# Rework of the start-up sequence that interleaves weight preparation with the first row-pairs of the first feed-forward layer

A Trainium2 kernel in Tile, reviewed for correctness before it was run.

## The reference

~~~python
import numpy as np
import jax
import jax.numpy as jnp
def _softmax(x, axis=-1):
    return jax.nn.softmax(x, axis=axis)
def _gelu(x):
    return jax.nn.gelu(x, approximate=True)
def _silu(x):
    return jax.nn.silu(x)
def _sigmoid(x):
    return jax.nn.sigmoid(x)
def _layernorm(x, axis=-1, eps=1e-05):
    m = jnp.mean(x, axis=axis, keepdims=True)
    v = jnp.var(x, axis=axis, keepdims=True)
    return (x - m) / jnp.sqrt(v + eps)
def _scatter_add(tgt, idx, src, axis=0):
    return tgt.at[idx].add(src)
def _segment_sum(src, seg, n):
    return jax.ops.segment_sum(src, seg, n)
kernel_name = 'mk_macaron_d1_jaxref_r4_75b678'
def setup_inputs(seed: int=0):
    np.random.seed(seed)
    _w = jnp.asarray
    def _L0_attn_setup():
        import jax, jax.numpy as jnp
        import numpy as np
        D_MODEL = 256
        D_K = 256
        B = 4
        T = 512
        key = jax.random.key(seed)
        k_x, k_q, k_k, k_v = jax.random.split(key, 4)
        s = 1.0 / np.sqrt(D_MODEL)
        return {'x': jax.random.normal(k_x, (B, T, D_MODEL), dtype=jnp.float32), 'Wq': jax.random.normal(k_q, (D_MODEL, D_K), dtype=jnp.float32) * s, 'Wk': jax.random.normal(k_k, (D_MODEL, D_K), dtype=jnp.float32) * s, 'Wv': jax.random.normal(k_v, (D_MODEL, D_K), dtype=jnp.float32) * s}
    _L0_attn_in = _L0_attn_setup()
    def _L0_ffn_setup():
        import jax, jax.numpy as jnp
        import numpy as np
        BLOCK = 16
        _GRID = jnp.array([0.0, 0.5, 1.0, 1.5, 2.0, 3.0, 4.0, 6.0], dtype=jnp.float32)
        _MID = jnp.array([0.25, 0.75, 1.25, 1.75, 2.5, 3.5, 5.0], dtype=jnp.float32)
        def fp4_quant_dequant(x):
            shape = x.shape
            xb = x.reshape(shape[:-1] + (shape[-1] // BLOCK, BLOCK))
            scale = jnp.max(jnp.abs(xb), axis=-1, keepdims=True) / 6.0
            scale = jnp.maximum(scale, jnp.float32(1e-12))
            xn = xb / scale
            idx = jnp.searchsorted(_MID, jnp.abs(xn))
            q = _GRID[idx] * jnp.sign(xn) * scale
            return q.reshape(shape)
        def fp4_linear(x, w):
            xq = fp4_quant_dequant(x)
            wq = fp4_quant_dequant(w)
            return jnp.einsum('bsk,nk->bsn', xq, wq)
        key = jax.random.key(seed)
        k1, k2, k3, k4 = jax.random.split(key, 4)
        H, I = (256, 704)
        x = jax.random.normal(k1, (4, 1024, H), dtype=jnp.float32)
        w_gate = jax.random.normal(k2, (I, H), dtype=jnp.float32) * 0.02
        w_up = jax.random.normal(k3, (I, H), dtype=jnp.float32) * 0.02
        w_down = jax.random.normal(k4, (H, I), dtype=jnp.float32) * 0.02
        return {'x': x, 'w_gate': w_gate, 'w_up': w_up, 'w_down': w_down}
    _L0_ffn_in = _L0_ffn_setup()
    _d = {'L0_attn_x': _L0_attn_in['x'], 'L0_attn_Wq': _L0_attn_in['Wq'], 'L0_attn_Wk': _L0_attn_in['Wk'], 'L0_attn_Wv': _L0_attn_in['Wv'], 'L0_ffn_w_gate': _L0_ffn_in['w_gate'], 'L0_ffn_w_up': _L0_ffn_in['w_up'], 'L0_ffn_w_down': _L0_ffn_in['w_down']}
    _x0 = _d['L0_attn_x']
    _d['L0_attn_x'] = jax.random.normal(jax.random.fold_in(jax.random.key(seed), 1), (4, 2048, 256), dtype=_x0.dtype)
    del _x0
    return _d
def reference(L0_attn_x, L0_attn_Wq, L0_attn_Wk, L0_attn_Wv, L0_ffn_w_gate, L0_ffn_w_up, L0_ffn_w_down):
    def _L0_attn_ref(x, Wq, Wk, Wv):
        import jax, jax.numpy as jnp
        import numpy as np
        D_MODEL = 256
        D_K = 256
        B = 4
        T = 512
        Q = jnp.einsum('btd,dk->btk', x, Wq)
        K = jnp.einsum('btd,dk->btk', x, Wk)
        V = jnp.einsum('btd,dk->btk', x, Wv)
        scale = 1.0 / jnp.sqrt(jnp.asarray(D_K, dtype=x.dtype))
        scores = jnp.einsum('bqk,bsk->bqs', Q, K) * scale
        t = scores.shape[1]
        causal = jnp.triu(jnp.ones((t, t), dtype=bool), k=1)
        scores = jnp.where(causal[None, :, :], jnp.asarray(-jnp.inf, dtype=scores.dtype), scores)
        weights = jax.nn.softmax(scores, axis=-1)
        return jnp.einsum('bqs,bsk->bqk', weights, V)
    def _L0_ffn_ref(x, w_gate, w_up, w_down):
        import jax, jax.numpy as jnp
        import numpy as np
        BLOCK = 16
        _GRID = jnp.array([0.0, 0.5, 1.0, 1.5, 2.0, 3.0, 4.0, 6.0], dtype=jnp.float32)
        _MID = jnp.array([0.25, 0.75, 1.25, 1.75, 2.5, 3.5, 5.0], dtype=jnp.float32)
        def fp4_quant_dequant(x):
            shape = x.shape
            xb = x.reshape(shape[:-1] + (shape[-1] // BLOCK, BLOCK))
            scale = jnp.max(jnp.abs(xb), axis=-1, keepdims=True) / 6.0
            scale = jnp.maximum(scale, jnp.float32(1e-12))
            xn = xb / scale
            idx = jnp.searchsorted(_MID, jnp.abs(xn))
            q = _GRID[idx] * jnp.sign(xn) * scale
            return q.reshape(shape)
        def fp4_linear(x, w):
            xq = fp4_quant_dequant(x)
            wq = fp4_quant_dequant(w)
            return jnp.einsum('bsk,nk->bsn', xq, wq)
        gate = fp4_linear(x, w_gate)
        y = fp4_linear(x, w_up)
        h = jax.nn.silu(gate) * y
        return fp4_linear(h, w_down)
    x = L0_attn_x
    x = x + 0.5 * _L0_ffn_ref(_layernorm(x, axis=-1), L0_ffn_w_gate, L0_ffn_w_up, L0_ffn_w_down)
    x = x + _L0_attn_ref(_layernorm(x, axis=-1), L0_attn_Wq, L0_attn_Wk, L0_attn_Wv)
    x = x + 0.5 * _L0_ffn_ref(_layernorm(x, axis=-1), L0_ffn_w_gate, L0_ffn_w_up, L0_ffn_w_down)
    return x
_drawn_inputs = setup_inputs
def setup_inputs(seed=0):
    import zlib
    import numpy as np
    out = dict(_drawn_inputs(seed))
    spreads = {}
    factors = {}
    for name, (base, spread) in spreads.items():
        noise = np.random.default_rng([zlib.crc32(name.encode()), seed]).standard_normal(out[name].shape)
        drawn = base * np.exp(spread * noise) if base else spread * noise
        out[name] = jnp.asarray(drawn.astype(out[name].dtype))
    for name, factor in factors.items():
        out[name] = (out[name] * factor).astype(out[name].dtype)
    return out
~~~

## The kernel before

This version read memory that it had not written, or went out of bounds:

~~~text
RuntimeError: Attempt to read data for sbuf tensor kd_75 (id: 18) accessed memory that's uninitialized
~~~

~~~python
from contextlib import ExitStack
import concourse.bass as bass
import concourse.tile as tile
from concourse import bass_isa, mybir
from concourse._compat import with_exitstack
F32 = mybir.dt.float32
F16 = mybir.dt.float16
BF16 = mybir.dt.bfloat16
I32 = mybir.dt.int32
U16 = mybir.dt.uint16
AF = mybir.ActivationFunctionType
ALU = mybir.AluOpType
AX = mybir.AxisListType
PSUM = bass.MemoryType.PSUM
P = 128
D = 256
DF = 704
BLK = 16
XB = D // BLK
HB = DF // BLK
UH = DF // 2
G = 512
TPG = G // P
PPG = G // (2 * P)
NKD = 17
PB = 8
FILL = 1
DOWN = 2.0**-14
NUDGE = 1.0 + 3.0 * 2.0**-10
ROUND = 1.5 * 2.0**32
UPB = 1.0 + 2.0**-22
FIX = 1.0 - 2.0**-21
C6 = UPB / 6.0
CLAMP = 1e-12 * UPB
EXPO = 0x7F800000
LN2 = 0.6931471805599453
def upper(ap):
    return ap.bitcast(BF16).rearrange("p (n two) -> p n two", two=2)[:, :, 1]
@with_exitstack
def macaron(ctx: ExitStack, tc: tile.TileContext, x, wqT, wkT, wv, wgu, wdn, out):
    nc = tc.nc
    V, S, T, GP, SY = nc.vector, nc.scalar, nc.tensor, nc.gpsimd, nc.sync
    B, N, _ = x.shape
    NG = N // G
    NPR = N // (2 * P)
    const = ctx.enter_context(tc.tile_pool(name="const", bufs=1))
    wguT = const.tile([P, 2, 2, 2 * DF], F16, name="wguT")
    wdT = const.tile([P, 2, NKD, P], F16, name="wdT")
    a16 = const.tile([P, 2, 2, D], F16, name="a16")
    wv16 = const.tile([P, 2, 2, D], F16, name="wv16")
    mask = const.tile([P, P], F32, name="mask")
    mhalf = const.tile([P, 2], F32, name="mhalf")
    GP.memset(mhalf, -0.5)
    GP.memset(mask, 0.0)
    GP.affine_select(
        out=mask, in_=mask, pattern=[[-1, P]], compare_op=ALU.is_ge, fill=-3.0e38,
        base=0, channel_multiplier=1,
    )
    MX_G, MX_U, MX_D, MX_V, MX_A = range(5)
    mx = const.tile([P, 5], F32, name="mx")
    ma = const.tile([P, 5], F32, name="ma")
    eb = const.tile([P, 5], F32, name="eb")
    cw = const.tile([P, 5], F32, name="cw")
    cgu = const.tile([P, 2], F32, name="cgu")
    icu = const.tile([P, 1], F32, name="icu")
    kd = const.tile([P, 1], F32, name="kd")
    ksc = const.tile([P, 2], F32, name="ksc")
    kv = const.tile([P, 1], F32, name="kv")
    def quads(lo, hi):
        while lo < hi:
            c, p0 = divmod(lo, P)
            p1 = min(p0 + {0: 128, 32: 32, 64: 64, 96: 32}[p0], p0 + hi - lo)
            yield c, p0, p1
            lo += p1 - p0
    xp = ctx.enter_context(tc.tile_pool(name="xp", bufs=2))
    fx = ctx.enter_context(tc.tile_pool(name="fx", bufs=2))
    fh = ctx.enter_context(tc.tile_pool(name="fh", bufs=2))
    sm = ctx.enter_context(tc.tile_pool(name="sm", bufs=4))
    ps_gu = ctx.enter_context(tc.tile_pool(name="ps_gu", bufs=2, space=PSUM))
    ps_sc = ctx.enter_context(tc.tile_pool(name="ps_sc", bufs=2, space=PSUM))
    ps_o = ctx.enter_context(tc.tile_pool(name="ps_o", bufs=2, space=PSUM))
    wstack = ExitStack()
    wp = wstack.enter_context(tc.tile_pool(name="wprep", bufs=1))
    gu = wp.tile([P, 11, D], F32, name="gu")
    dn = wp.tile([P, 2, DF], F32, name="dn")
    qt = wp.tile([P, 2, D], F32, name="qt")
    kt = wp.tile([P, 2, D], F32, name="kt")
    vt = wp.tile([P, 2, D], F32, name="vt")
    gbm = wp.tile([P, 11, XB], F32, name="gbm")
    dbm = wp.tile([P, 2, HB], F32, name="dbm")
    gparts = [slice(0, 3), slice(3, 6), slice(6, 9), slice(9, 11)]
    own = const.tile([P, 2, 11], F32, name="own")
    GP.memset(own, 0.0)
    for r0 in range(0, 2 * DF, UH):
        for c, p0, p1 in quads(r0, r0 + UH):
            GP.memset(own[p0:p1, (r0 // UH) % 2, c : c + 1], 1.0)
    def load_gu():
        for c in gparts:
            SY.dma_start(gu[:, c, :], wgu.rearrange("(c p) d -> p c d", p=P)[:, c, :])
    def load_rest():
        SY.dma_start(dn, wdn.rearrange("(c p) d -> p c d", p=P))
        for t, w in ((qt, wqT), (kt, wkT), (vt, wv)):
            SY.dma_start(t, w.rearrange("(c p) d -> p c d", p=P))
    def norms(k, floor):
        GP.partition_all_reduce(ma[:, k], mx[:, k], P, bass_isa.ReduceOp.max)
        V.tensor_scalar(ma[:, k], ma[:, k], floor, None, ALU.max)
        V.tensor_scalar(eb[:, k].bitcast(I32), ma[:, k].bitcast(I32), EXPO, None, ALU.bitwise_and)
        V.tensor_scalar(cw[:, k].bitcast(I32), eb[:, k].bitcast(I32), EXPO, None, ALU.bitwise_xor)
    def block_max(bm, w, nb):
        V.tensor_reduce(
            bm, w.rearrange("p r (k b) -> p r b k", b=nb), AX.X, ALU.max, apply_absolute_value=True
        )
    def quantise(w, bm, rsc, nr, nb, parts, dst, done):
        sx = wp.tile([P, nr, nb], F32, name=f"wsx{nb}")
        inv = wp.tile([P, nr, nb], F32, name=f"winv{nb}")
        f = wp.tile([P, nr, nb * BLK], F16, name=f"wf{nb}")
        V.tensor_scalar(sx, bm, C6, CLAMP, ALU.mult, ALU.max)
        for r in parts:
            V.reciprocal(inv[:, r, :], sx[:, r, :])
            n = r.stop - r.start
            rk = lambda ap: ap[:, r, :].rearrange("p r (k b) -> p r k b", b=nb)
            flat = lambda ap: ap[:, r, :].rearrange("p r n -> p (r n)")
            bc = lambda ap: ap[:, r, None, :].to_broadcast([P, n, BLK, nb])
            V.tensor_tensor(rk(w), rk(w), bc(inv), ALU.mult)
            S.activation(flat(f), upper(flat(w)), AF.Copy, scale=DOWN * NUDGE)
            fr = flat(f).bitcast(U16)
            V.tensor_scalar(fr, fr, ROUND, ROUND, ALU.add, ALU.subtract)
        V.tensor_tensor(sx, sx, rsc, ALU.mult)
        V.tensor_scalar(sx, sx, 2.0**24, None, ALU.mult)
        for r in parts:
            n = r.stop - r.start
            rk = lambda ap: ap[:, r, :].rearrange("p r (k b) -> p r k b", b=nb)
            bc = lambda ap: ap[:, r, None, :].to_broadcast([P, n, BLK, nb])
            V.tensor_tensor(rk(w), rk(f), bc(sx), ALU.mult)
            S.copy(dst[:, r, 0, :], w[:, r, :])
            ins = V.tensor_tensor(dst[:, r, 1, :], w[:, r, :], dst[:, r, 0, :], ALU.subtract)
            done(r)
        return ins
    def prepare_gu():
        rmx = wp.tile([P, 2, 11], F32, name="rmx")
        for c in gparts:
            block_max(gbm[:, c, :], gu[:, c, :], XB)
        V.tensor_reduce(rmx[:, 1, :], gbm, AX.X, ALU.max)
        V.tensor_tensor(rmx[:, 0, :], rmx[:, 1, :], own[:, 0, :], ALU.mult)
        V.tensor_tensor(rmx[:, 1, :], rmx[:, 1, :], own[:, 1, :], ALU.mult)
        V.tensor_reduce(mx[:, 0:2], rmx, AX.X, ALU.max)
        norms(slice(MX_G, MX_U + 1), 6.0 * CLAMP)
        V.tensor_scalar(cgu, eb[:, 0:2], 2.0**-20 * FIX, None, ALU.mult)
        V.reciprocal(icu, cgu[:, 1:2])
        V.tensor_scalar(icu, icu, CLAMP, None, ALU.mult)
        rsc = wp.tile([P, 11], F32, name="rsc")
        V.tensor_scalar(rsc, own[:, 1, :], cw[:, 1:2], None, ALU.mult)
        V.scalar_tensor_tensor(rsc, own[:, 0, :], cw[:, 0:1], rsc, ALU.mult, ALU.add)
        gn = wp.tile([P, 11, 2, D], F16, name="gn")
        def done(r):
            for c in range(r.start, r.stop):
                SY.dma_start_transpose(
                    wguT[:, :, :, c * P : (c + 1) * P].rearrange("p a b t -> p (a b) t"),
                    gn[:, c, :, :].rearrange("p a d -> p (a d)"),
                )
        return quantise(gu, gbm, rsc[:, :, None].to_broadcast([P, 11, XB]), 11, XB, gparts, gn, done)
    def prepare_dn():
        block_max(dbm, dn, HB)
        V.tensor_reduce(mx[:, MX_D : MX_D + 1], dbm, AX.XY, ALU.max)
        norms(slice(MX_D, MX_D + 1), 6.0 * CLAMP)
        V.tensor_tensor(kd, cgu[:, 1:2], eb[:, MX_D : MX_D + 1], ALU.mult)
        V.tensor_scalar(kd, kd, 2.0**-21 * FIX, None, ALU.mult)
        dq = wp.tile([P, 2, 2, DF], F16, name="dq")
        tail = DF - 5 * P
        def done(r):
            m = r.start
            de = wp.tile([P, 2, P], F16, name="de", bufs=2)
            for a in range(2):
                S.copy(de[:, a, :tail], dq[:, m, a, 5 * P :])
                S.copy(de[:, a, tail:], dq[:, m, a, : P - tail])
            SY.dma_start_transpose(wdT[:, m, 0:5, :], dq[:, m, 0, : 5 * P])
            SY.dma_start_transpose(wdT[:, m, 5:10, :], dq[:, m, 1, : 5 * P])
            SY.dma_start_transpose(wdT[:, m, 10:12, :], de.rearrange("p a t -> p (a t)"))
            SY.dma_start_transpose(wdT[:, m, 12:17, :], dq[:, m, 0, P - tail :])
        rsc = cw[:, MX_D : MX_D + 1, None].to_broadcast([P, 2, HB])
        quantise(dn, dbm, rsc, 2, HB, [slice(0, 1), slice(1, 2)], dq, done)
    def prepare_attn():
        at = wp.tile([P, 2, D], F32, name="at")
        for m in range(2):
            pa = ps_o.tile([P, 512], F32, name="po")
            for c in range(2):
                T.matmul(pa[:, :D], qt[:, c, m * P : (m + 1) * P], kt[:, c, :], start=c == 0, stop=c == 1)
            S.copy(at[:, m, :], pa[:, :D])
        V.tensor_reduce(mx[:, MX_V : MX_V + 1], vt, AX.XY, ALU.max, apply_absolute_value=True)
        V.tensor_reduce(mx[:, MX_A : MX_A + 1], at, AX.XY, ALU.max, apply_absolute_value=True)
        norms(slice(MX_V, MX_A + 1), 1e-30)
        V.tensor_scalar(ksc[:, 0:1], eb[:, MX_A : MX_A + 1], 2.0**-21, None, ALU.mult)
        V.tensor_scalar(ksc[:, 1:2], eb[:, MX_A : MX_A + 1], -(2.0**-21), None, ALU.mult)
        V.tensor_scalar(kv, eb[:, MX_V : MX_V + 1], 2.0**-6, None, ALU.mult)
        c13 = wp.tile([P, 2], F32, name="c13")
        V.tensor_scalar(c13, cw[:, MX_V : MX_A + 1], 2.0**12, None, ALU.mult)
        for w16, w, k in ((wv16, vt, 0), (a16, at, 1)):
            S.activation(w16[:, 0, :, :], w, AF.Copy, scale=c13[:, k : k + 1])
            V.scalar_tensor_tensor(w16[:, 1, :, :], w, c13[:, k : k + 1], w16[:, 0, :, :], ALU.mult, ALU.subtract)
    def layernorm(xt, sums, pre):
        nm = sm.tile([P, 2], F32, name=f"{pre}nm")
        sq = sm.tile([P, 2], F32, name=f"{pre}sq")
        xc = fx.tile([P, 2, D], F32, name="xc", bufs=4)
        junk = fx.tile([P, D], BF16, name=f"{pre}junk", bufs=1)
        S.activation(nm, sums, AF.Copy, scale=-1.0 / D)
        for j in range(2):
            S.activation(xc[:, j, :], xt[:, j, :], AF.Identity, bias=nm[:, j : j + 1])
            S.activation(junk, xc[:, j, :], AF.Square, accum_out=sq[:, j : j + 1])
        ve = sm.tile([P, 2], F32, name=f"{pre}ve")
        rs = sm.tile([P, 2], F32, name=f"{pre}rs")
        r2 = sm.tile([P, 2], F32, name=f"{pre}r2")
        GP.tensor_scalar(ve, sq, 1.0 / D, 1e-5, ALU.mult, ALU.add)
        GP.tensor_tensor(rs, ve, mhalf, ALU.pow)
        GP.tensor_tensor(r2, rs, rs, ALU.mult)
        GP.tensor_tensor(r2, r2, ve, ALU.mult)
        GP.tensor_scalar(r2, r2, -0.5, 1.5, ALU.mult, ALU.add)
        GP.tensor_tensor(rs, rs, r2, ALU.mult)
        return xc, rs
    def ffn_x(xc, rs):
        bm = sm.tile([P, 2, XB], F32, name="xbm")
        V.tensor_reduce(
            bm, xc.rearrange("p j (k b) -> p j b k", b=XB), AX.X, ALU.max, apply_absolute_value=True
        )
        sx = sm.tile([P, 2, XB], F32, name="xs")
        inv = sm.tile([P, 2, XB], F32, name="xinv")
        sh = sm.tile([P, 2, XB], BF16, name="xsh")
        sl = sm.tile([P, 2, XB], F16, name="xsl")
        rb = rs[:, :, None].to_broadcast([P, 2, XB])
        V.tensor_tensor(sx, bm, rb, ALU.mult)
        V.tensor_scalar(sx, sx, C6, CLAMP, ALU.mult, ALU.max)
        V.reciprocal(inv, sx)
        V.tensor_tensor(inv, inv, rb, ALU.mult)
        S.activation(sh, sx, AF.Copy, scale=2.0**23)
        V.scalar_tensor_tensor(sl, sx, 2.0**23, sh, ALU.mult, ALU.subtract)
        xk = xc.rearrange("p j (k b) -> p j k b", b=XB)
        V.tensor_tensor(xk, xk, inv[:, :, None, :].to_broadcast([P, 2, BLK, XB]), ALU.mult)
        f = fx.tile([P, 2, D], F16, name="xf")
        fl = f.rearrange("p j d -> p (j d)")
        S.activation(fl, upper(xc.rearrange("p j d -> p (j d)")), AF.Copy, scale=DOWN * NUDGE)
        V.tensor_scalar(fl.bitcast(U16), fl.bitcast(U16), ROUND, ROUND, ALU.add, ALU.subtract)
        q = fx.tile([P, 2, 2, BLK, XB], F16, name="xq", bufs=1)
        gk = f.rearrange("p j (k b) -> p j k b", b=XB)
        for a, sc in ((0, sh), (1, sl)):
            V.tensor_tensor(q[:, :, a], gk, sc[:, :, None, :].to_broadcast([P, 2, BLK, XB]), ALU.mult)
        qT = fx.tile([P, 8, P], F16, name="xqT")
        SY.dma_start_transpose(qT, q.rearrange("p j h k b -> p (j h k b)"))
        return qT
    def ffn_gu(qT):
        h = fh.tile([P, 2, DF], F32, name="h")
        for j in range(2):
            for u in range(2):
                pu = ps_gu.tile([P, 2, 512], F32, name="pu")
                for s in range(2):
                    c0 = (2 * u + s) * UH
                    for c in range(2):
                        for a in range(2):
                            T.matmul(
                                pu[:, s, :UH], qT[:, 4 * j + c, :], wguT[:, a, c, c0 : c0 + UH],
                                start=c == 0 and a == 0, stop=False,
                            )
                    for c in range(2):
                        T.matmul(
                            pu[:, s, :UH], qT[:, 4 * j + 2 + c, :], wguT[:, 0, c, c0 : c0 + UH],
                            start=False, stop=c == 1,
                        )
                sg = fh.tile([P, UH], F32, name="sg")
                silu(S.activation(sg, pu[:, 0, :UH], AF.Silu, scale=cgu[:, 0:1]))
                V.tensor_tensor(h[:, j, u * UH : (u + 1) * UH], sg, pu[:, 1, :UH], ALU.mult)
        return h
    def ffn_h(h):
        bm = sm.tile([P, 2, HB], F32, name="hbm")
        sx = sm.tile([P, 2, HB], F32, name="hs")
        inv = sm.tile([P, 2, HB], F32, name="hinv")
        sh = sm.tile([P, 2, HB], BF16, name="hsh")
        sl = sm.tile([P, 2, HB], F16, name="hsl")
        mt = sm.tile([P, 1], F32, name="hmt")
        et = sm.tile([P, 1], F32, name="het")
        pt = sm.tile([P, 1], F32, name="hpt")
        V.tensor_reduce(bm, h.rearrange("p j (k b) -> p j b k", b=HB), AX.X, ALU.max, apply_absolute_value=True)
        V.tensor_scalar(sx, bm, C6, icu, ALU.mult, ALU.max, accum_out=mt)
        V.reciprocal(inv, sx)
        hk = h.rearrange("p j (k b) -> p j k b", b=HB)
        V.tensor_tensor(hk, hk, inv[:, :, None, :].to_broadcast([P, 2, BLK, HB]), ALU.mult)
        V.tensor_scalar(et.bitcast(I32), mt.bitcast(I32), EXPO, None, ALU.bitwise_and)
        V.tensor_scalar(pt.bitcast(I32), et.bitcast(I32), EXPO, None, ALU.bitwise_xor)
        S.activation(pt, pt, AF.Copy, scale=2.0**22)
        S.activation(sh, sx, AF.Copy, scale=pt)
        V.scalar_tensor_tensor(sl, sx, pt, sh, ALU.mult, ALU.subtract)
        S.activation(et, et, AF.Copy, scale=kd)
        f = fh.tile([P, 2, DF], F16, name="hf", bufs=1)
        fl = f.rearrange("p j n -> p (j n)")
        S.activation(fl, upper(h.rearrange("p j n -> p (j n)")), AF.Copy, scale=DOWN * NUDGE)
        V.tensor_scalar(fl.bitcast(U16), fl.bitcast(U16), ROUND, ROUND, ALU.add, ALU.subtract)
        q = fh.tile([P, 2, 2, BLK, HB], F16, name="hq", bufs=1)
        gk = f.rearrange("p j (k b) -> p j k b", b=HB)
        for a, sc in ((0, sh), (1, sl)):
            V.tensor_tensor(q[:, :, a], gk, sc[:, :, None, :].to_broadcast([P, 2, BLK, HB]), ALU.mult)
        hT = fh.tile([P, 2, 11, P], F16, name="hT")
        for j in range(2):
            SY.dma_start_transpose(hT[:, j, :, :], q[:, j].rearrange("p h k b -> p (h k b)"))
        return hT, et
    chunks = [(i, i) for i in range(5)] + [(i, 5 + i) for i in range(5)]
    chunks += [(5, 10), (5, 11)] + [(6 + i, 12 + i) for i in range(5)]
    def ffn_down(hT, et, xt, sums):
        for j in range(2):
            po = ps_o.tile([P, 512], F32, name="po")
            for n, (a, b) in enumerate(chunks):
                T.matmul(
                    po[:, :D].rearrange("p (m o) -> p m o", m=2), hT[:, j, a, :], wdT[:, :, b, :],
                    start=n == 0, stop=n == NKD - 1,
                )
            V.scalar_tensor_tensor(
                xt[:, j, :], po[:, :D], et, xt[:, j, :], ALU.mult, ALU.add, accum_out=sums[:, j : j + 1]
            )
    def attn_x(xc, rs, h0, xT):
        r11 = sm.tile([P, 2], F32, name="r11")
        GP.tensor_scalar(r11, rs, 2.0**11, None, ALU.mult)
        xs = fx.tile([P, 2, 2, D], F16, name="xs", bufs=1)
        for j in range(2):
            S.activation(xs[:, j, 0, :], xc[:, j, :], AF.Copy, scale=r11[:, j : j + 1])
            V.scalar_tensor_tensor(
                xs[:, j, 1, :], xc[:, j, :], r11[:, j : j + 1], xs[:, j, 0, :], ALU.mult, ALU.subtract
            )
            t = h0 + j
            SY.dma_start_transpose(
                xT[:, :, :, t * P : (t + 1) * P].rearrange("p a b t -> p (a b) t"),
                xs[:, j].rearrange("p a d -> p (a d)"),
            )
    def attn_vy(h0, xT, vv, y16):
        for t in range(h0, h0 + 2):
            pv = ps_o.tile([P, 512], F32, name="po")
            for n, (xh, wh) in enumerate(((0, 0), (0, 1), (1, 0))):
                for c in range(2):
                    T.matmul(
                        pv[:, :D], xT[:, xh, c, t * P : (t + 1) * P], wv16[:, wh, c, :],
                        start=n == 0 and c == 0, stop=n == 2 and c == 1,
                    )
            S.activation(vv[:, t, 0, :D], pv[:, :D], AF.Copy, scale=2.0**-18)
            V.scalar_tensor_tensor(vv[:, t, 1, :D], pv[:, :D], 2.0**-18, vv[:, t, 0, :D], ALU.mult, ALU.subtract)
        cols = slice(h0 * P, (h0 + 2) * P)
        py = ps_o.tile([P, 2, D], F32, name="po")
        for m in range(2):
            for n, (ah, xh) in enumerate(((0, 0), (0, 1), (1, 0))):
                for c in range(2):
                    T.matmul(
                        py[:, m, :], a16[:, ah, c, m * P : (m + 1) * P], xT[:, xh, c, cols],
                        start=n == 0 and c == 0, stop=n == 2 and c == 1,
                    )
        S.activation(y16[:, 0], py, AF.Copy, scale=2.0**-18)
        V.scalar_tensor_tensor(y16[:, 1], py, 2.0**-18, y16[:, 0], ALU.mult, ALU.subtract)
    def attn_scores(q, j, xts, y16):
        L = (q + 1) * P
        sc = ap_.tile([P, N], F32, name="sc")
        mc = sm.tile([P, NG + 1], F32, name="mc")
        k = 0
        for s0 in range(0, L, G):
            w = min(G, L - s0)
            ps = ps_sc.tile([P, 512], F32, name="ps")
            for n, (yh, xh) in enumerate(((0, 0), (0, 1), (1, 0))):
                for dc in range(2):
                    T.matmul(
                        ps[:, :w], y16[:, yh, dc, j * P : (j + 1) * P], xts[s0 // G][:, xh, dc, :w],
                        start=n == 0 and dc == 0, stop=n == 2 and dc == 1,
                    )
            f = w if s0 + w < L else w - P
            if f:
                V.tensor_scalar(
                    sc[:, s0 : s0 + f], ps[:, :f], 1.0, None, ALU.mult, ALU.max, accum_out=mc[:, k : k + 1]
                )
                k += 1
            if f < w:
                V.tensor_tensor_reduce(
                    sc[:, L - P : L], ps[:, f:w], mask, 1.0, -3.0e38, ALU.add, ALU.max, accum_out=mc[:, k : k + 1]
                )
                k += 1
        nb = sm.tile([P, 1], F32, name="nb")
        mr = mc[:, 0:1]
        if k > 1:
            mr = sm.tile([P, 1], F32, name="mr")
            V.tensor_reduce(mr, mc[:, :k], AX.X, ALU.max)
        V.tensor_scalar(nb, mr, ksc[:, 1:2], 15.0 * LN2, ALU.mult, ALU.add)
        return sc, nb
    def attn_exp(q, sc, nb):
        L = (q + 1) * P
        softexp(S.activation(sc[:, :L], sc[:, :L], AF.Exp, bias=nb, scale=ksc[:, 0:1]))
        pTs = []
        for s0 in range(0, L // P, PB):
            n = min(PB, L // P - s0)
            pp = ap_.tile([P, 2, PB * P], F16, name="pp", bufs=2)
            pT = ap_.tile([P, 2, PB, P], F16, name="pT", bufs=4)
            es = sc[:, s0 * P : (s0 + n) * P]
            S.copy(pp[:, 0, : n * P], es)
            V.tensor_tensor(pp[:, 1, : n * P], es, pp[:, 0, : n * P], ALU.subtract)
            if n == PB:
                SY.dma_start_transpose(pT.rearrange("p a s q -> p (a s) q"), pp.rearrange("p a s -> p (a s)"))
            else:
                for hl in range(2):
                    SY.dma_start_transpose(pT[:, hl, :n, :], pp[:, hl, : n * P])
            pTs.append(pT)
        return pTs
    def attn_pv(q, pTs, vvs, xt, sums):
        nblk = q + 1
        po = ps_o.tile([P, 512], F32, name="po")
        for s in range(nblk):
            v = vvs[s // TPG]
            pT = pTs[s // PB]
            sb = s % TPG
            i = s % PB
            T.matmul(po[:, : D + 1], pT[:, 0, i, :], v[:, sb, 0, : D + 1], start=s == 0, stop=False)
            T.matmul(po[:, :D], pT[:, 0, i, :], v[:, sb, 1, :D], start=False, stop=False)
            T.matmul(po[:, : D + 1], pT[:, 1, i, :], v[:, sb, 0, : D + 1], start=False, stop=s == nblk - 1)
        rc = sm.tile([P, 1], F32, name="rc")
        V.reciprocal(rc, po[:, D : D + 1])
        V.tensor_tensor(rc, rc, kv, ALU.mult)
        V.scalar_tensor_tensor(xt, po[:, :D], rc, xt, ALU.mult, ALU.add, accum_out=sums)
    last = {"silu": None, "exp": None}
    def nosync(ins, before):
        if before is not None:
            tc.add_manual_dep(
                ins.ins, before.ins.name,
                mybir.DependencyInfo(mybir.DependencyClass.NoSync, mybir.DependencyReason.DATA),
                reason="activation tables",
            )
    def silu(ins):
        nosync(ins, last["exp"])
        last["silu"] = ins
    def softexp(ins):
        nosync(ins, last["silu"])
        last["exp"] = ins
    prs = [(b, p) for b in range(B) for p in range(NPR)]
    nn = len(prs)
    xt, s1, s2, y16s, ln1, lna, ln2, qT1, qT2, h1, h2, hT1, hT2, scs, pTs, xts, vvs = ({} for _ in range(17))
    def rows(ap, n):
        b, p = prs[n]
        return ap[b, p * 2 * P : (p + 1) * 2 * P, :].rearrange("(j p) d -> p j d", p=P)
    def load(n):
        xt[n] = xp.tile([P, 2, D], F32, name="xt", bufs=12)
        SY.dma_start(xt[n], rows(x, n))
    def ln_first(n):
        s0 = sm.tile([P, 2], F32, name="s0")
        junk = fx.tile([P, D], BF16, name="xjunk", bufs=1)
        for j in range(2):
            S.activation(junk, xt[n][:, j, :], AF.Copy, accum_out=s0[:, j : j + 1])
        ln1[n] = layernorm(xt[n], s0, "f")
    def down1(n):
        s1[n] = sm.tile([P, 2], F32, name="s1")
        ffn_down(*hT1.pop(n), xt[n], s1[n])
    def lnattn(n):
        k = n // PPG
        if n % PPG == 0:
            xts[k] = kvp.tile([P, 2, 2, G], F16, name="xT")
            vvs[k] = kvp.tile([P, TPG, 2, D + 2], F16, name="vv")
            GP.memset(vvs[k][:, :, 0, D : D + 1], 1.0)
        attn_x(*layernorm(xt[n], s1[n], "a"), (n % PPG) * 2, xts[k])
    def vy(n):
        k = n // PPG
        y16s[n] = ap_.tile([P, 2, 2, 2 * P], F16, name="y16")
        attn_vy((n % PPG) * 2, xts[k], vvs[k], y16s[n])
    def ks(n):
        b, p = prs[n]
        return [b * NG + i for i in range(p // PPG + 1)]
    def scores(n, j):
        q = 2 * prs[n][1] + j
        scs[n, j] = attn_scores(q, j, [xts[k] for k in ks(n)], y16s[n])
    def exps(n, j):
        pTs[n, j] = attn_exp(2 * prs[n][1] + j, *scs.pop((n, j)))
    def pv(n, j):
        if j == 0:
            s2[n] = sm.tile([P, 2], F32, name="s2")
        attn_pv(2 * prs[n][1] + j, pTs.pop((n, j)), [vvs[k] for k in ks(n)], xt[n][:, j, :], s2[n][:, j : j + 1])
    def down2(n):
        s3 = sm.tile([P, 2], F32, name="s3")
        ffn_down(*hT2.pop(n), xt[n], s3)
        SY.dma_start(rows(out, n), xt[n])
    def at(n, f, *a):
        if 0 <= n < nn:
            f(n, *a)
    def x1(n):
        qT1[n] = ffn_x(*ln1.pop(n))
    def x2(n):
        qT2[n] = ffn_x(*ln2.pop(n))
    def gu1(n):
        h1[n] = ffn_gu(qT1.pop(n))
    def gu2(n):
        h2[n] = ffn_gu(qT2.pop(n))
    def hh1(n):
        hT1[n] = ffn_h(h1.pop(n))
    def hh2(n):
        hT2[n] = ffn_h(h2.pop(n))
    def lnlast(n):
        ln2[n] = layernorm(xt[n], s2[n], "g")
    f1 = iter(range(nn))
    def f1_step():
        m = next(f1, None)
        if m is None:
            return
        at(m + 2, load)
        at(m + 1, ln_first)
        gu1(m)
        hh1(m)
        at(m - 1, down1)
        at(m + 1, x1)
        if m == nn - 1:
            down1(m)
    load(0)
    load_gu()
    load(1)
    load_rest()
    ln_first(0)
    x1(0)
    with tc.issue_after(prepare_gu().ins):
        f1_step()
        prepare_dn()
        f1_step()
        prepare_attn()
    wstack.close()
    kvp = ctx.enter_context(tc.tile_pool(name="kvp", bufs=5))
    ap_ = ctx.enter_context(tc.tile_pool(name="ap", bufs=2))
    for n in range(-1, nn + 4):
        at(n, scores, 0)
        at(n - 2, x2)
        f1_step()
        at(n, exps, 0)
        at(n - 1, pv, 1)
        at(n - 3, down2)
        at(n + 1, lnattn)
        at(n + 1, vy)
        at(n, scores, 1)
        at(n - 1, lnlast)
        at(n - 2, gu2)
        if n < FILL:
            f1_step()
        at(n, exps, 1)
        at(n - 2, hh2)
        at(n, pv, 0)
def _blocked(a, axis):
    import numpy as np
    a = np.moveaxis(np.asarray(a), axis, -1)
    s = a.shape
    a = a.reshape(s[:-1] + (s[-1] // BLK, BLK)).swapaxes(-1, -2).reshape(s)
    return np.ascontiguousarray(np.moveaxis(a, -1, axis))
def _unblocked(a):
    import numpy as np
    s = a.shape
    return np.ascontiguousarray(a.reshape(s[:-1] + (BLK, s[-1] // BLK)).swapaxes(-1, -2).reshape(s))
def layout(L0_attn_x, L0_attn_Wq, L0_attn_Wk, L0_attn_Wv, L0_ffn_w_gate, L0_ffn_w_up, L0_ffn_w_down):
    import numpy as np
    wg = _blocked(_blocked(L0_ffn_w_gate, 0), 1)
    wu = _blocked(_blocked(L0_ffn_w_up, 0), 1)
    return {
        "x": _blocked(L0_attn_x, 2),
        "wqT": np.ascontiguousarray(_blocked(L0_attn_Wq, 0).T),
        "wkT": np.ascontiguousarray(_blocked(L0_attn_Wk, 0).T),
        "wv": _blocked(_blocked(L0_attn_Wv, 0), 1),
        "wgu": np.concatenate([wg[:UH], wu[:UH], wg[UH:], wu[UH:]]),
        "wdn": _blocked(_blocked(L0_ffn_w_down, 0), 1),
    }
def kernel(**inputs):
    import concourse.bacc as bacc
    from concourse.bass_utils import run_bass_kernel_spmd
    arrays = layout(**inputs)
    nc = bacc.Bacc("TRN2", target_bir_lowering=False, num_devices=1)
    aps = {k: nc.dram_tensor(k, a.shape, F32, kind="ExternalInput").ap() for k, a in arrays.items()}
    out = nc.dram_tensor("out", arrays["x"].shape, F32, kind="ExternalOutput").ap()
    with tile.TileContext(nc, schedule_with_timeline_sim=True) as tc:
        macaron(tc, out=out, **aps)
    r = run_bass_kernel_spmd(nc, [arrays], core_ids=[0])
    return _unblocked(r.results[0]["out"])
~~~

## The change

The start-up overlaps FP4 weight quantisation with the first feed-forward work, so the engines are not idle while the down-projection and attention weights are prepared. The first pipeline step for row-pair 0 is written out by hand. Its load, layernorm, gate/up matmuls and the next pair's quantisation run before `prepare_dn()`, and the quantisation of its hidden activations runs after it, because that stage uses the scale `kd` which `prepare_dn()` computes. The second step then runs whole, followed by `prepare_attn()` and the unchanged main loop.

~~~diff
--- before.py
+++ after.py
@@ -508,10 +508,15 @@
     load_rest()
     ln_first(0)
     x1(0)
     with tc.issue_after(prepare_gu().ins):
-        f1_step()
+        next(f1)
+        load(2)
+        ln_first(1)
+        gu1(0)
+        x1(1)
         prepare_dn()
+        hh1(0)
         f1_step()
         prepare_attn()
     wstack.close()
     kvp = ctx.enter_context(tc.tile_pool(name="kvp", bufs=5))
~~~

## The check

The check is the build for the chip, then a run in the instruction-level simulator with its race detector on. The run must end, and the outputs must be finite and agree with the reference within bounds. The ways it can end:

A. it passes
B. a data race: two accesses to the same memory (SBUF, PSUM or DRAM) that nothing orders, a PSUM bank conflict among them
C. a semaphore race: a wait that different increments can meet, or an increment or clear that is not ordered with a wait and can change what the wait sees
D. deadlock or hang: instructions wait on each other for ever, whether the build finds the cycle, the simulator stops, or the run times out
E. NaN or inf turns up in an output or on the way
F. wrong values: finite, but they differ from the reference by more than the check allows
G. a read of memory that was never written or still holds another tile's data, or an access out of bounds
H. the build refuses the kernel: no space, an operand or instruction that the hardware rules do not allow, or a check of the builder such as low-precision accumulation
I. the chip stops the program with an error

## The review, before the run

**Order of `kd`, the value that failed before.** Its only writers are the two Vector instructions in `prepare_dn`: `V.tensor_tensor(kd, cgu[:, 1:2], ...)` and the in-place `V.tensor_scalar(kd, kd, 2.0**-21 * FIX, ...)`. Its only reader outside `prepare_dn` is `S.activation(et, et, AF.Copy, scale=kd)` in `ffn_h`. The first `ffn_h` is now `hh1(0)`, traced after `prepare_dn()`, so Tile records the read-after-write and makes ScalarE wait. The inputs are written earlier: `cgu` in `prepare_gu`, and `eb[:, MX_D]` by `norms` just above.

**Is the unrolled step complete?** `f1_step` for m = 0 would do load(2), ln_first(1), gu1(0), hh1(0), no down1(-1), then x1(1). The new text does each once, and `next(f1)` consumes 0. The following `f1_step()` takes m = 1: load(3), ln_first(2), gu1(1), hh1(1), down1(0), x1(2). `qT1[1]`, `hT1[0]` and `ln1[2]` all exist when popped. The main loop still starts at m = 2, so its `lnattn(0)` finds `s1[0]`.

**Other first reads.**
- `gu1(0)` reads `wguT` and `cgu`, both from `prepare_gu`. The four `gparts` cover all 11 row chunks.
- `down1(0)` reads all 17 chunks of `wdT`. The transposes fill 0:5, 5:10, 10:12 and 12:17 for both m, and `de` is filled as 64 + 64 columns.
- Outside `prepare_attn()`, `a16`, `wv16`, `ksc` and `kv` are first read in the main loop, after `prepare_attn()`.
- In attention, `mc` is read only up to `k`. The ones column of `vv` is memset, and short `pp`/`pT` pieces are read only to `n`.

**Slots.**
- `h` (2): pair 0 stays live across `prepare_dn`. gu1(1) takes the second slot, but only after hh1(0) in trace order.
- `xqT` (2): x1(0) and x1(1) fill both; x1(2) waits for gu1(0), which needs nothing later.
- `xq`, `hf`, `hq` (1): each is freed by its own transposes or multiplies.
- `xc` (4): at most two are live in the prologue.
- `hT` (2): hh1(0) and hh1(1) fill both, and down1(0) frees one before m = 2. In steady state hh1(m) can wait for down1(m-1), traced after it. down1(m-1) does not depend on hh1(m), so it can be scheduled first. This pattern is unchanged, and the previous version reached execution with it.
- `s1` (4) peaks at four live: 2, 3, 4, 5 when n = 1. `xt` (12) peaks at eleven.
- `kvp` (5) holds four groups of a batch plus the first of the next.

**PSUM.** `ps_gu` takes 2 × 2 banks, `ps_sc` 2 and `ps_o` 2, so eight in all. Each accumulation group has its own bank, except the two halves of `po` in `attn_vy`, which share one. Those run one after the other in disjoint columns, so the second start cannot damage the finished first half. In `attn_pv` the first matmul covers D + 1 columns with start set; the later ones accumulate into subsets.

**Ordering edges.** `tc.issue_after` makes Vector work in the block follow the last Vector instruction of `prepare_gu`. That instruction depends on nothing in the block, so there is no cycle. The `silu`/`softexp` edges still point backward in trace order.

**Numerics.** The change touches no arithmetic. Rounding the F16 bits to multiples of 512 gives the grid 0, 0.5, 1, 1.5, 2, 3, 4, 6. The scales close:
- Gate/up carries 2^9 · 2^11/eb, undone by `cgu` = eb · 2^-20.
- Down carries 2^20/(et · eb), undone by `et * kd` with 2^-21, which includes the 0.5.
- Scores carry 2^17/eb, and `ksc` = eb · 2^-21 includes 1/16.

The exponentials peak at 2^15, inside F16.

**Least trust.** Everything after the first `ffn_h` never executed in the previous version: the down projection, attention and the second feed-forward. A fault there would have been hidden by the `kd` error. FP4 decisions near midpoints are the most sensitive numeric place. Reading closed each suspicion, but no run confirms this part.

A 0.87, B 0.01, C 0.01, D 0.03, E 0.01, F 0.03, G 0.02, H 0.01, I 0.01

Forecast: A.

## The result

The version passed the check.

## Why

**The earlier failure decides the main point.** The version before the change stopped on "sbuf tensor kd_75 (id: 18) accessed memory that's uninitialized". There the first `f1_step()` stood ahead of `prepare_dn()`. Its `hh1(0)` traced `S.activation(et, et, AF.Copy, scale=kd)` before either instruction that writes `kd`. Tile builds its edges from the access history in the order of the trace, so a read traced first gets no wait on a later write.

**What orders it now.** `hh1(0)` stands after `prepare_dn()`. The two writes, `V.tensor_tensor(kd, cgu[:, 1:2], ...)` and the in-place `V.tensor_scalar(kd, kd, 2.0**-21 * FIX, ...)`, are in the history when the activation is traced, and ScalarE waits for them. The stages left ahead, `ln_first(1)`, `gu1(0)` and `x1(1)`, do not read `kd` or `wdT`. Putting `hh1(0)` one line higher would restore the earlier order.

**The first read of `wdT`.** It is in `down1(0)`, inside the whole `f1_step()` (m = 1) after `prepare_dn()`. The four transposes fill 0:5, 5:10, 10:12 and 12:17, which are the 17 chunks that `chunks` names. Moving `hh1(0)` and that `f1_step()` above `prepare_dn()` would leave `down1(0)` with no edge to those transposes (not run).

**The hand-written step is complete.** For m = 0 the function would call `load(2)`, `ln_first(1)`, `gu1(0)`, `hh1(0)` and `x1(1)`; `at(m - 1, down1)` does nothing at -1. All five calls are present, and `next(f1)` uses up 0. Most slips here would stop the Python build at a missing dictionary key (not run):
- without `next(f1)`, a second `gu1(0)` finds `qT1[0]` gone;
- without `ln_first(1)`, `x1(1)` finds no `ln1[1]`;
- without `hh1(0)`, `down1(0)` finds no `hT1[0]`;
- without `load(2)`, `ln_first(2)` finds no `xt[2]`.

The order against `prepare_dn()` has no such guard.

**Slots.** Pair 0 holds one of two `h` slots across `prepare_dn()`; `gu1(1)` takes the other, and `hh1(0)` waits for nothing in `gu1(1)`. `xqT` has two slots: `x1(0)` and `x1(1)` fill them, and `gu1(0)`, already traced, frees one for `x1(2)`.

A tight tag is `hT`, two slots shared by both layers. In the main loop at n, before `f1_step` (m = n + 5 from n = 1 on), `hT1[m-1]` and, from n = 3, `hT2[n-3]` may both be live. In code order the waiter `hh1(m)` comes first and the holder `down1(m-1)` after it. `down1(m-1)` reads an `hT` filled earlier and takes nothing from `hh1(m)`, so it can run first and free the slot.

**Engine order.** `prepare_gu()` is evaluated before the `issue_after` block opens. The Vector edges therefore point to an earlier instruction that depends on nothing inside, and by themselves they close no cycle.

**PSUM.** The pools take 4 + 2 + 2 banks. In `attn_vy` two groups share one `po` bank, but the first finishes before the second starts, in other columns. The PSUM page of the Trainium skill says a start clears status bits and leaves the data. Opening both groups at once would lose partial sums (not run).

**What is not settled.** The pass shows that later stages, which the earlier run did not get past, meet the check on these inputs. It does not show how much margin remains near FP4 midpoints, nor whether the new order saves time.

## On a chip

The pass leaves open whether, on other inputs, ScalarE's tables give values close enough for FP4 choices near a midpoint in the hidden activations and the second feed-forward. The Trainium skill's ScalarE page says results are piecewise-cubic approximations and not fp32-exact, with `exp` measured up to 165 ULP off; it gives no figure for the Silu used here. No chip run is shown.

## The review in hindsight

The forecast was right. The deciding step was to list the writers and the reader of `kd` and note that "The first `ffn_h` is now `hh1(0)`, traced after `prepare_dn()`". The review then compared the unrolled calls with `f1_step` at m = 0 and followed the first reads of `wdT`, `a16`, `wv16`, `ksc` and `kv`, which covers several ways the earlier fault could have returned under another name.

Two counts are incomplete. For `s1` it gives a peak of four, but at n = 26 the last `f1_step` also calls `down1(31)`, so in code order five tiles (27 to 31) meet four slots; `down1(31)` can wait for `lnattn(27)`, which takes nothing from it. For `hT` it names only first-layer tiles: "In steady state hh1(m) can wait for down1(m-1)". `hh2` calls the same `ffn_h`, so its tiles share the two slots. The conclusion survives because `down1(m-1)` still needs nothing from `hh1(m)`, and the review also noted that the pattern was unchanged from a version that built and began to run.

It was right to put least trust in the stages after the first `ffn_h`, which the earlier run had not been shown to pass.

## What to carry to other kernels

When start-up work is interleaved by hand, list every tensor the preparation writes and check that each first reader is traced after all the writers it needs: Tile derives waits from the trace, and a reader traced too early has no wait on the write and can read unwritten memory. When a loop step is unrolled to split it, compare the calls one by one with the loop body and check that the iterator has advanced. After an early failure is fixed, read all later stages afresh, since the failed run says little about them.
